# A change to a kernel

A Trainium2 kernel in raw Bass. Each change is traced through the code before it is run; then its result is given, and at the end why.

## The inputs

From the reference program:

~~~python
kernel_name = 'mk_prb_d1_jaxref_r8_47442a'
_drawn_inputs = setup_inputs
def setup_inputs(seed: int=0):
    np.random.seed(seed)
    _w = jnp.asarray
    def _L0_attn_setup():
        import jax, jax.numpy as jnp
        import numpy as np
        B, N, D_MODEL, H = (4, 256, 128, 16)
        key = jax.random.key(seed)
        k1, k2, k3 = jax.random.split(key, 3)
        x = jax.random.normal(k1, (B, N, D_MODEL), dtype=jnp.float32)
        Wqkv = jax.random.normal(k2, (3 * D_MODEL, D_MODEL), dtype=jnp.float32) * 0.02
        bqkv = jnp.zeros((3 * D_MODEL,), dtype=jnp.float32)
        Wo = jax.random.normal(k3, (D_MODEL, D_MODEL), dtype=jnp.float32) * 0.02
        bo = jnp.zeros((D_MODEL,), dtype=jnp.float32)
        return {'x': x, 'Wqkv': Wqkv, 'bqkv': bqkv, 'Wo': Wo, 'bo': bo}
    _L0_attn_in = _L0_attn_setup()
    def _L0_ffn_setup():
        import jax, jax.numpy as jnp
        import numpy as np
        B, S, E, H, NE, TOP_K = (4, 256, 128, 256, 8, 2)
        key = jax.random.key(seed)
        ks = jax.random.split(key, 5)
        s = 0.02
        return {'x': jax.random.normal(ks[0], (B, S, E), jnp.float32), 'w1': jax.random.normal(ks[1], (NE, E, H), jnp.float32) * s, 'b1': jnp.zeros((NE, H), jnp.float32), 'w2': jax.random.normal(ks[2], (NE, H, H), jnp.float32) * s, 'b2': jnp.zeros((NE, H), jnp.float32), 'w3': jax.random.normal(ks[3], (NE, H, E), jnp.float32) * s, 'b3': jnp.zeros((NE, E), jnp.float32), 'gate_w': jax.random.normal(ks[4], (E, NE), jnp.float32) * s, 'gate_b': jnp.zeros((NE,), jnp.float32)}
    _L0_ffn_in = _L0_ffn_setup()
    _d = {'L0_attn_x': _L0_attn_in['x'], 'L0_attn_Wqkv': _L0_attn_in['Wqkv'], 'L0_attn_bqkv': _L0_attn_in['bqkv'], 'L0_attn_Wo': _L0_attn_in['Wo'], 'L0_attn_bo': _L0_attn_in['bo'], 'L0_ffn_w1': _L0_ffn_in['w1'], 'L0_ffn_b1': _L0_ffn_in['b1'], 'L0_ffn_w2': _L0_ffn_in['w2'], 'L0_ffn_b2': _L0_ffn_in['b2'], 'L0_ffn_w3': _L0_ffn_in['w3'], 'L0_ffn_b3': _L0_ffn_in['b3'], 'L0_ffn_gate_w': _L0_ffn_in['gate_w'], 'L0_ffn_gate_b': _L0_ffn_in['gate_b']}
    _x0 = _d['L0_attn_x']
    _d['L0_attn_x'] = jax.random.normal(jax.random.fold_in(jax.random.key(seed), 1), (16, 512, 128), dtype=_x0.dtype)
    del _x0
    return _d
def setup_inputs(seed=0):
    import zlib
    import numpy as np
    out = dict(_drawn_inputs(seed))
    spreads = {'L0_attn_bqkv': (0.0, 0.357),
     'L0_attn_bo': (0.0, 0.1),
     'L0_ffn_b1': (0.0, 0.8),
     'L0_ffn_b2': (0.0, 0.8),
     'L0_ffn_b3': (0.0, 0.334),
     'L0_ffn_gate_b': (0.0, 0.474)}
    factors = {'L0_attn_Wqkv': 8.0,
     'L0_ffn_w1': 8.0,
     'L0_ffn_w2': 8.0,
     'L0_ffn_w3': 8.0,
     'L0_ffn_gate_w': 2.89}
    for name, (base, spread) in spreads.items():
        noise = np.random.default_rng([zlib.crc32(name.encode()), seed]).standard_normal(out[name].shape)
        drawn = base * np.exp(spread * noise) if base else spread * noise
        out[name] = jnp.asarray(drawn.astype(out[name].dtype))
    for name, factor in factors.items():
        out[name] = (out[name] * factor).astype(out[name].dtype)
    return out
~~~

## The kernel

This version passes the check below. Parts that the changes do not touch are left out, as marked.

~~~python
import concourse.bass as bass
from concourse import mybir
from contextlib import ExitStack
F32, BF16, I32, U32 = mybir.dt.float32, mybir.dt.bfloat16, mybir.dt.int32, mybir.dt.uint32
ALU, ACT, AX = mybir.AluOpType, mybir.ActivationFunctionType, mybir.AxisListType
P = 128
HEADS, HD = 16, 8
NB, SEQ, D = 16, 512, 128
CH = SEQ // P
TILES = NB * CH
NE, HID = 8, 256
SPLITS = 3
STACK = SPLITS * SPLITS * HD
SROWS = STACK + SPLITS
QUAD = 4
UNITS = HEADS // QUAD * CH
PAIR, SECOND = 48, 16
VW = PAIR * HEADS // 2
SLOT = 256
ETILES = 72
# ... lines 21 to 27 stand in the diff
EPS = 1e-5
SCALE = 1.0 / float(HD) ** 0.5
def build_block_kernel(nc, x, wq, wk, wv, wo, bq, bk, bv, bo, gate_w, gate_b, wall, ident, tri, iota, prio, out):
    with ExitStack() as ctx:
        def sb(name, shape, dt=F32):
            return ctx.enter_context(nc.sbuf_tensor(name, shape, dt))
        def sem(name):
            return ctx.enter_context(nc.semaphore(name))
        xn = sb("xn", [P, TILES, D])
        wq_s, wk_s, wv_s, wo_s = (sb(n, [P, P]) for n in ("wq_s", "wk_s", "wv_s", "wo_s"))
# ... lines 38 to 51 left out
        qstack = [sb(f"qstack{i}", [P, HEADS, SEQ], BF16) for i in range(2)]
# ... lines 53 to 55 left out
        mx, mr = sb("mx", [P, CH, HEADS]), sb("mr", [P, CH, HEADS])
# ... lines 57 to 59 left out
        rden, att = sb("rden", [P, CH, HEADS]), sb("att", [P, CH, D])
        xres = sb("xres", [P, CH, D])
        attT = ot[:, 0, :]
# ... lines 63 to 88 left out
        col = [flat(ys[k // 4])[:, k % 4 * TILES:(k % 4 + 1) * TILES] for k in range(8)]
        logit, shifted, ex, w_gate = wide[0:4]
        picks, rank = wide[4:6], wide[6]
        sums = xT[0][:, 0:10 * NE].rearrange("p (k m) -> p k m", k=2)
        spare_marks = xT[0][:, 10 * NE:10 * NE + SPARE * NE]
        end, base, first_spare = xT[1][:, 0:NE], xT[1][:, NE:2 * NE], xT[1][:, 2 * NE:3 * NE]
        gathered = [w_e[i][:, 0:2 * CH * D].rearrange("p (k d) -> p k d", d=D) for i in range(2)]
        outbuf = [w_e[2][:, i * CH * D:(i + 1) * CH * D].rearrange("p (c d) -> p c d", d=D) for i in range(2)]
        psS = ctx.enter_context(nc.psum_tensor("psS", [P, 4, 512], F32))
        psM = ctx.enter_context(nc.psum_tensor("psM", [P, 2, 512], F32))
        psV = ctx.enter_context(nc.psum_tensor("psV", [P, 512], F32))
        psX = ctx.enter_context(nc.psum_tensor("psX", [P, 512], F32))
        max_banks = [psM[:, 0, :], psM[:, 1, :], psX[:, :]]
# ... lines 102 to 110 left out
        x_v = x.rearrange("b (p c) d -> b p (c d)", c=CH)
# ... lines 112 to 132 left out
        s_kones, s_spare, s_spared = sem("s_kones"), sem("s_spare"), sem("s_spared")
# ... lines 134 to 136 left out
        s_stack = [[sem(f"s_stack{i}{q}") for q in range(HEADS // QUAD)] for i in range(2)]
        s_vp, s_v = sem("s_vp"), sem("s_v")
        s_mxmm, s_mx, s_mp = sem("s_mxmm"), sem("s_mx"), sem("s_mp")
        s_mt, s_mT, s_mw, s_mrow = sem("s_mt"), sem("s_mT"), sem("s_mw"), sem("s_mrow")
        s_st, s_exp, s_pvu, s_ot = sem("s_st"), sem("s_exp"), sem("s_pvu"), sem("s_ot")
        s_outt, s_rd, s_norm = sem("s_outt"), sem("s_rd"), sem("s_norm")
        s_att, s_attT, s_wo = sem("s_att"), sem("s_attT"), sem("s_wo")
        s_xres, s_xb, s_res = sem("s_xres"), sem("s_xb"), sem("s_res")
# ... lines 145 to 149 left out
        s_h2m, s_h2, s_ym, s_y = sem("s_h2m"), sem("s_h2"), sem("s_ym"), sem("s_y")
        s_gath = [sem(f"s_gath{i}") for i in range(2)]
        s_out = [sem(f"s_out{i}") for i in range(2)]
        AHEAD = 1
        s_half, s_comb = sem("s_half"), sem("s_comb")
# ... lines 155 to 161 stand in the diff
            return [("q", g), ("k", g), ("v", g)]
        AHEAD_OF_MAX = [("turn", 0), ("q", 0), ("k", 0), ("turn", 1), ("v", 0), ("deviation", 1), ("q", 1), ("k", 1),
# ... lines 164 to 169 left out
        BEHIND_MAX = sum([project(g) for g in range(13, NB)], [])
        RUN_UP = AHEAD_OF_MAX + BESIDE_MAX + BEHIND_MAX
        ROUTED = (3, 5, 6, 7, 8, 10)
        RANK_HEAD = 12
# ... lines 174 to 186 stand in the diff
                    steps.append(("slot_turn", t + 2))
# ... lines 188 to 197 stand in the diff
            return 2 * QUAD * (q // 2) + 2 * j + q % 2
# ... lines 199 to 206 stand in the diff
            eng.sem_inc(s_settled, 1)
        def rows_written(eng, g):
            eng.wait_ge(s_rows[g % 2], ROWS * (g // 2 + 1))
        def has_qk(b):
            return b + 3 < NB
        def has_next(b):
            return b + 1 < NB
        SEGMENTS = (0, 1, 2, 3, 4, 8, 12, NB)
        def segment(g):
            return sum(g >= first for first in SEGMENTS[1:-1])
        def scattered_all(eng):
# ... lines 218 to 224 stand in the diff
            return 72 + k // 2
# ... lines 226 to 240 stand in the diff
            for dst, src in ((xn[:, 0:2 * CH, :].rearrange("p (b c) d -> p b (c d)", c=CH), x_v[0:2]),
                             (xn[:, 2 * CH:4 * CH, :].rearrange("p (b c) d -> p b (c d)", c=CH), x_v[2:4])):
                sp.dma_start(dst, src.rearrange("b p k -> p b k")).then_inc(s_x[0], 16)
            for dst, src in ((ident_s[:, :], ident), (wq_s[:, :], wq), (wk_s[:, :], wk), (wv_s[:, :], wv),
                             (wo_s[:, :], wo), (bq_s[:, :], bq), (bk_s[:, :], bk),
# ... lines 246 to 249 left out
                sp.dma_start(dst, src).then_inc(s_const, 16)
            for b in range(4, NB, 2):
                sp.dma_start(xn[:, CH * b:CH * (b + 2), :].rearrange("p (b c) d -> p b (c d)", c=CH),
                             x_v[b:b + 2].rearrange("b p k -> p b k")).then_inc(s_x[b // 4], 16)
# ... lines 254 to 257 left out
            def write_rows(g, pair, par, parts=parts):
                sp.wait_ge(s_part, 8 * (g + 1))
                settle(sp)
                if g >= 2:
                    for q in range(HEADS // QUAD):
                        sp.wait_ge(s_stack[par][q], 32 * pair)
                for i in range(SPLITS):
                    for side in range(2):
                        rows = stack_d[side, par].rearrange("h (d i j) t -> i j (h d) t", i=SPLITS, j=SPLITS)
                        for_part = rows[i] if side == 0 else rows[:, i]
                        sp.dma_start(for_part.rearrange("n p t -> p n t"),
                                     parts[:, side, i, None, :].to_broadcast([P, SPLITS, SEQ])) \
                            .then_inc(s_rows[g % 2], 16)
# ... lines 271 to 283 left out
            def write_max(g, par):
                sp.wait_ge(s_mT, g + 1)
                sp.dma_start(max_d[par], mT[:, :]).then_inc(s_mw, 16)
            def read_max(g, par):
                sp.wait_ge(s_mw, 16 * (g + 1))
                sp.dma_start(qstack[par][STACK:SROWS, :, :],
                             max_d[par].rearrange("(s h) t -> s h t", s=SPLITS)).then_inc(s_mrow, 16)
# ... lines 291 to 330 left out
            def body(b, i, par, moe):
                if has_qk(b):
# ... lines 333 to 336 left out
                if has_next(b):
                    sp.wait_ge(s_v, b + 1)
# ... lines 339 to 347 stand in the diff
                    sp.wait_ge(s_y, AHEAD + PER * (b - MOE0))
                    settle(sp)
                    for t in range(WBUFS):
                        n = PER * (b - MOE0) + t
                        if t < XBUFS:
                            load_rows(n, t)
# ... lines 354 to 375 stand in the diff
                        sp.wait_ge(s_xt, PER * (b - MOE0) + turned + 1)
                        load_rows(PER * (b - MOE0) + turned + XBUFS, turned)
                    if t + WBUFS < PER:
                        settle(sp)
                        e = expert_of(n + WBUFS)
                    sp.wait_ge(s_y, AHEAD + n + 1)
                    if t + WBUFS < PER:
# ... lines 383 to 385 left out
            def store_out(g):
                if has_next(g):
                    sp.wait_ge(s_comb, g + 1)
                else:
                    sp.wait_ge(s_res, AHEAD + NB)
                sp.dma_start(out_v[g], outbuf[g % 2].rearrange("p c d -> p (c d)")).then_inc(s_out[g % 2], 16)
# ... lines 392 to 395 left out
            for i in range(2):
                sp.wait_ge(s_out[i], 16 * NB // 2)
        @block.gpsimd
        def _(pool):
            def split(g, qk_f=qk_f, parts=parts):
# ... lines 401 to 405 left out
                for side, s_f in ((0, s_qf), (1, s_kf)):
# ... lines 407 to 412 left out
                    pool.wait_ge(s_part, at + 1)
# ... lines 414 to 515 left out
            def add_bias(b):
                pool.wait_ge(s_xres, 16 * (b + 1))
# ... lines 518 to 538 left out
            def blank(i):
                link(pool.memset(v_s[i][:, :, :], 0.0))
                pool.memset(pairs(v_s[i])[:, :, HD:PAIR:PAIR - SECOND], 1.0).then_inc(s_ones, 1)
# ... lines 542 to 552 left out
            def body(b, i, par, moe):
                if not moe and b == 0:
# ... lines 555 to 561 stand in the diff
                for u in range(UNITS if not moe else 0):
                    now = UNITS * b + u
                    for t in range(TILES):
                        if scatter_unit(t) == now:
                            paced(now)
# ... lines 567 to 572 stand in the diff
                        if 0 <= now - gather_unit(g) < CH:
                            paced(now)
                            gather(g, now - gather_unit(g))
                    for g in range(NB - 1):
                        if combine_unit(g) == now:
                            paced(now)
                            combine(g)
                    if u == 2 and has_next(b):
                        place_v(b + 1)
                    if u == 6 and has_qk(b):
                        split(b + 3)
                    if u == UNITS // 2:
                        add_bias(b)
                if moe:
                    place_v(b + 1)
                    split(b + 3)
                    add_bias(b)
            batches(body)
        @block.scalar
        def _(act):
# ... lines 593 to 596 left out
            def step(kind, t, b):
                if kind == "pv_last":
                    act.wait_ge(s_pvu, UNITS * (b + 1))
# ... lines 600 to 606 stand in the diff
                    for c in range(2):
                        act.activation(h1[:, c, :], psS[:, 0, c * SLOT:(c + 1) * SLOT], ACT.Gelu,
                                       bias=w_e[t % WBUFS][:, BIAT + c:BIAT + c + 1]).then_inc(s_h1, 1)
                elif kind in ("mid0", "mid1"):
                    n, c = PER * (b - MOE0) + t, int(kind[3])
                    act.wait_ge(s_h2m, 2 * n + c + 1)
                    act.activation(h2[:, c, :], psS[:, MID_BANKS[c], 0:SLOT], ACT.Gelu,
                                   bias=w_e[t % WBUFS][:, BIAT + 2 + c:BIAT + 3 + c]).then_inc(s_h2, 1)
            act.wait_ge(s_const, CONSTANTS)
            def gate_out(i):
# ... lines 617 to 619 left out
                act.activation(gate_T[i % 2], psV[:, :], ACT.Copy).then_inc(s_lt, 1)
            def run_up(kind, g):
                if kind == "deviation":
                    deviation(g)
                elif kind == "turn":
                    act.wait_ge(s_gxt, g + 1)
                    act.activation(turned[g], psS[:, g % 2, :], ACT.Copy).then_inc(s_gx, 1)
                elif kind == "gates":
                    gate_out(g)
                elif kind in ("q", "k"):
                    at, mm, done, bank, bias = (0, s_qp, s_qf, 2, bq_s) if kind == "q" else (1, s_kp, s_kf, 3, bk_s)
                    act.wait_ge(mm, g + 1)
                    if g >= 6:
                        act.wait_ge(s_park_qk[g % 3], 16 * ((g - 3) // 3))
                    dst = first_f[g][:, at, :] if g < 3 else qk_out[g % 3][:, at, :]
                    act.activation(dst, psS[:, bank, :], ACT.Identity, bias=bias[:, 0:1]).then_inc(done, 1)
                elif kind == "v":
# ... lines 637 to 639 left out
                    act.activation(v_outs[(g - 1) % 3] if g else v_f[:, :], psV[:, :], ACT.Copy).then_inc(s_v_f, 1)
            def routing(n):
# ... lines 642 to 644 left out
                else:
                    act.wait_ge(s_rank, 1)
                    for dst, i in ((wide[0], 0), (wide[1], 1), (wide[2], 1)):
                        act.activation(dst, psS[:, i, :], ACT.Copy).then_inc(s_ranked, 1)
# ... lines 649 to 653 left out
            def body(b, i, par, moe):
                for u in range(UNITS):
                    if b == 0 and u == 1:
                        rows_written(act, 1)
                        rows_written(act, 2)
                        act.wait_ge(s_park_qk[2], 16 * 4)
                    if b == 0 and u == UNITS // 2:
# ... lines 661 to 676 stand in the diff
                for c in range(CH):
                    mm = pe.transpose(dst[:, c * P:(c + 1) * P], rows[:, c, :], ident_s[:, :])
                mm.then_inc(done, 1)
            def quarters(dst, lhsT, rhs):
                for n in range(4):
# ... lines 682 to 696 stand in the diff
                pe.wait_ge(s_exp, 2 * UNITS * b + 2 * u + 2)
# ... lines 698 to 704 stand in the diff
                second = q % 2
                for j in range(QUAD):
                    at = PAIR * (QUAD * (q // 2) + j) + second * SECOND
                    mm = pe.matmul(psV[32 * j:32 * (j + 1), :], v_s[par][:, kc, at:at + 32],
                                   probs[:, u % CH, j, :], start=(kc == 0 and not second),
                                   stop=(kc == CH - 1 and bool(second)), tile_position=(0, 32 * j))
                mm.then_inc(s_pvu, 1)
                return mm
            def step(kind, t, b, par, moe=False):
                if kind == "pv_last":
# ... lines 715 to 720 stand in the diff
                    mm.then_inc(s_mt, 1)
                elif kind in ("out0", "out1", "out2", "out3"):
# ... lines 723 to 743 stand in the diff
                    n, w = PER * (b - MOE0) + t, w_e[t % WBUFS]
                    landed = 16 * (PER // XBUFS * (b - MOE0) + t // XBUFS + 1)
                    if kind == "slot_turn":
# ... lines 747 to 749 left out
                        elif t:
                            pe.wait_ge(s_xT, n)
                            pe.wait_ge(s_y, AHEAD + n - 2)
                        for c in range(2):
                            mm = pe.transpose(psS[:, 2, c * P:(c + 1) * P], xs[t % XBUFS][:, c, :], ident_s[:, :])
                        mm.then_inc(s_xt, 1)
                    elif kind == "up":
                        pe.wait_ge(s_w[t % WBUFS], 16 * (PER // WBUFS * (b - MOE0) + t // WBUFS + 1))
# ... lines 758 to 760 left out
                        for c in range(2):
                            mm = pe.matmul(psS[:, 0, c * SLOT:(c + 1) * SLOT], w[:, c * P:(c + 1) * P],
                                           xT[t % 2][:, :], start=True, stop=True)
                        mm.then_inc(s_h1m, 1)
                    elif kind in ("mid0", "mid1"):
# ... lines 766 to 768 left out
                        for k in range(2):
                            if c == 0:
                                pe.wait_ge(s_h1, 2 * n + k + 1)
                            at = W2AT + k * HID + c * P
                            mm = pe.matmul(psS[:, MID_BANKS[c], 0:SLOT], w[:, at:at + P], h1[:, k, :],
                                           start=(k == 0), stop=(k == 1))
                        mm.then_inc(s_h2m, 1)
                    elif kind == "down":
                        pe.wait_ge(s_xT, min(n + 3, PER * (b - MOE0 + 1)))
                        if t:
                            pe.wait_ge(s_y, AHEAD + n)
# ... lines 780 to 790 left out
            def run_up(kind, g):
# ... lines 792 to 806 left out
                elif kind == "v":
# ... lines 808 to 811 left out
                    for c in range(CH):
                        mm = pe.matmul(psV[:, c * P:(c + 1) * P], turned[g][:, c * P:(c + 1) * P], wv_s[:, :],
                                       start=True, stop=True)
                    mm.then_inc(s_vp, 1)
                elif kind == "gates":
# ... lines 817 to 820 left out
                    for j in range(4):
                        mm = pe.matmul(psV[32 * j:32 * (j + 1), :], gw_s[:, :], turned[4 * g + j], start=True,
                                       stop=True, tile_position=(0, 32 * j))
                    mm.then_inc(s_logit, 1)
                elif kind == "logits":
                    pe.wait_ge(s_lt, g + 1)
                    if g == 3:
                        pe.wait_ge(s_gx, NB - 1)
                    for c in range(CH):
                        mm = pe.transpose(logit_bank(g)[:, c * P:(c + 1) * P], gate_T[g % 2][:, c * P:(c + 1) * P],
                                          ident_s[:, :])
                    mm.then_inc(s_ltt, 1)
            for kind, g in AHEAD_OF_MAX:
                run_up(kind, g)
            beside = iter(BESIDE_MAX)
            done = 0
# ... lines 837 to 843 stand in the diff
                if n == 4 * RANK_HEAD + 3:
                    pe.wait_ge(s_cst, 1)
                    pe.wait_ge(s_pick, 1)
                    pe.wait_ge(s_gx, NB)
                    pe.wait_ge(s_lread, NB // 4)
                    for i, m in enumerate((tri_b, ones_b)):
                        mm = pe.matmul(psS[:, i, :], m, pair_b, start=True, stop=True)
                    mm.then_inc(s_rank, 1)
            step("max_turn", None, -1, 1)
            for kind, g in BEHIND_MAX:
                run_up(kind, g)
            pe.wait_ge(s_qf, NB)
            pe.wait_ge(s_kf, NB)
            pe.wait_ge(s_ranked, 3)
# ... lines 858 to 891 stand in the diff
            def link(ins):
                done[0] += 1
                ins.then_inc(s_dve, 1)
                dve.wait_ge(s_dve, done[0])
            dve.sem_inc(s_res, AHEAD)
            dve.sem_inc(s_y, AHEAD)
            for place in s_yst:
                dve.sem_inc(place, 16 * AHEAD)
            def statistics(i):
# ... lines 901 to 913 left out
                dve.scalar_tensor_tensor(out=var, in0=tmp, scalar=1.0 / D, in1=sq, op0=ALU.mult,
                                         op1=ALU.add).then_inc(s_var, 1)
            def normalise(i):
                t0, t1 = TILES // LN_GROUPS * i, TILES // LN_GROUPS * (i + 1)
                dve.wait_ge(s_sd, i + 1)
                link(dve.reciprocal(small[:, 4, t0:t1], small[:, 3, t0:t1]))
                for t in range(t0, t1):
# ... lines 921 to 931 stand in the diff
                dve.tensor_scalar(part[0], mx[:, :, :], -1.0, None, ALU.mult).then_inc(s_mp, 1)
                dve.wait_ge(s_mp, 4 * g + 1)
                dve.scalar_tensor_tensor(out=mr[:, :, :], in0=mx[:, :, :], scalar=-1.0, in1=part[0], op0=ALU.mult,
                                         op1=ALU.subtract).then_inc(s_mp, 1)
                dve.wait_ge(s_mp, 4 * g + 2)
                dve.tensor_copy(part[1], mr[:, :, :]).then_inc(s_mp, 1)
                dve.wait_ge(s_mp, 4 * g + 3)
                dve.tensor_tensor(part[2], mr[:, :, :], part[1], ALU.subtract).then_inc(s_mp, 1)
            def step(kind, t, b, par, moe=False):
                if kind == "max_turn":
                    dve.wait_ge(s_mt, b + 2)
                    if b >= 0:
                        dve.wait_ge(s_mw, 16 * (b + 1))
# ... lines 945 to 952 stand in the diff
                        dve.wait_ge(s_park_v[2], 16 * 5)
                    dve.tensor_tensor(att[:, c, :].rearrange("p (h e) -> p h e", e=HD), src[:, :, 0:HD],
                                      rden[:, c, :, None].to_broadcast([P, HEADS, HD]), ALU.mult).then_inc(s_norm, 1)
                elif kind == "wo":
                    dve.wait_ge(s_wo, b + 1)
                    dve.wait_ge(s_xb, b + 1)
                    if b < MOE1:
                        scattered(b)
                    total = xn[:, CH * b:CH * (b + 1), :]
# ... lines 962 to 968 stand in the diff
                    dve.wait_ge(s_xt, n + 1)
                    dve.tensor_copy(xT[t % 2][:, :], psS[:, 2, 0:SLOT]).then_inc(s_xT, 1)
                elif kind == "down":
                    n = PER * (b - MOE0) + t
                    dve.wait_ge(s_ym, n + 1)
                    dve.wait_ge(s_yst[t % XBUFS], 16 * AHEAD + 16 * (PER // XBUFS * (b - MOE0) + t // XBUFS))
                    w = w_e[t % WBUFS][:, B3AT:B3AT + D]
                    dve.tensor_tensor(ys[t % XBUFS][:, :, :], psS[:, 2, 0:2 * D].rearrange("p (c d) -> p c d", d=D),
                                      w[:, None, :].to_broadcast([P, 2, D]), ALU.add).then_inc(s_y, 1)
            def scattered(b):
                first = SEGMENTS[segment(b)]
                dve.wait_ge(s_scat[segment(b)], 2 * 16 * CH * (SEGMENTS[segment(b) + 1] - first))
            def read_logits(i):
                dve.wait_ge(s_ltt, i + 1)
                for j in range(4):
                    dst = logit[:, NE * CH * (4 * i + j):NE * CH * (4 * i + j + 1)].rearrange("p (c e) -> p c e", e=NE)
                    src = logit_bank(i).rearrange("p (c j e) -> p j c e", c=CH, j=4)[:, j, :, 0:NE]
                    ins = dve.tensor_tensor(dst, src, gb_s[:, None, :].to_broadcast([P, CH, NE]), ALU.add)
                ins.then_inc(s_lread, 1)
            def route(n):
                if n == 0:
                    dve.wait_ge(s_lread, NB // 4)
                    dve.tensor_reduce(col[0], v3(logit), AX.X, ALU.max).then_inc(s_gdve, 1)
                elif n == 1:
                    dve.wait_ge(s_gsum, 1)
                    dve.reciprocal(col[2], col[1]).then_inc(s_gdve, 1)
                else:
# ... lines 996 to 1001 left out
                    else:
                        link(dve.tensor_reduce(col[3], v3(rank), AX.X, ALU.max))
                        dve.tensor_tensor(v3(picks[k]), v3(rank), tok(col[3]), ALU.is_equal).then_inc(s_gdve, 1)
            def place_experts():
                dve.wait_ge(s_ranked, 2)
                tiles, count = sums[:, 0, 0:NE], sums[:, 1, 0:NE]
# ... lines 1008 to 1014 left out
                while n < NE:
                    dve.tensor_copy(sums[:, :, r:r + n], sums[:, :, p:p + n])
                    link(dve.tensor_tensor(sums[:, :, r + n:r + NE], sums[:, :, p + n:p + NE], sums[:, :, p:p + NE - n],
                                           ALU.add))
                    p, r, n = r, (r % (3 * NE)) + NE, 2 * n
                link(dve.tensor_copy(end, sums[:, 0, p:p + NE]))
                link(dve.tensor_tensor(base, end, tiles, ALU.subtract))
                dve.tensor_scalar(base, base, float(SLOT), None, ALU.mult).then_inc(s_base, 1)
# ... lines 1023 to 1034 stand in the diff
                    marks = v3(c[:, 0:n * NE])
                    link(dve.tensor_tensor(marks, iota_s[:, t0:t0 + n, None].to_broadcast([P, n, NE]),
                                           end[:, None, :].to_broadcast([P, n, NE]), ALU.is_ge))
                    link(dve.tensor_reduce(c[:, n * NE:n * NE + n], marks, AX.X, ALU.add))
# ... lines 1039 to 1054 left out
            at, j = spare_j[:, SPARE:SPARE + 1], spare_j[:, 0:SPARE]
            link(dve.tensor_reduce(at, tri_f, AX.X, ALU.add))
            link(dve.tensor_scalar(at, at, -1.0, float(P - 1), ALU.mult, ALU.add))
            link(dve.tensor_scalar(j, iota_s[:, 0:SPARE], float(P), at, ALU.mult, ALU.add))
            for i in range(3):
                read_logits(i)
# ... lines 1061 to 1067 stand in the diff
            dve.wait_ge(s_kones, 1 + 2 * 16)
            step("max_turn", None, -1, 1)
# ... lines 1070 to 1082 stand in the diff
    from concourse.bass_utils import run_bass_kernel_spmd
    get = lambda n: np.asarray(inputs[n])
    x = np.ascontiguousarray(get("L0_attn_x"))
    rows = get("L0_attn_Wqkv").reshape(HEADS, 3, HD, D)
    bias = get("L0_attn_bqkv").reshape(HEADS, 3, HD)
    w1, w2, w3 = get("L0_ffn_w1"), get("L0_ffn_w2"), get("L0_ffn_w3")
# ... lines 1089 to 1095 left out
        b2.reshape(NE, 2, P).transpose(0, 2, 1)], axis=2)
# ... lines 1097 to 1112 left out
~~~

## The check

Each version is built for the chip and then run in the instruction-level simulator with its race detector on. The run must end, and the outputs must be finite and agree with the reference within bounds. A version can fail by a data race, a semaphore race, a deadlock, NaN or inf, wrong values, a read of memory that it has not written, or a refusal by the build. The simulator fills memory that was never written with NaN and refuses most reads of bytes that still belong to an earlier tile.

## Change 1, to the kernel above

~~~diff
--- before.py
+++ after.py
@@ -21,7 +21,7 @@
 SPARE = (ETILES * SLOT - 2 * NB * SEQ) // P
 WCOLS = HID + 2 * HID + 2 * D + D + 4
 W2AT, W3AT, B3AT, BIAT = HID, 3 * HID, 3 * HID + 2 * D, 3 * HID + 3 * D
-MOE0, MOE1, PER = 5, 8, 24
+MOE0, MOE1, PER = 5, 6, 72
 WBUFS, XBUFS = 4, 3
 assert PER % WBUFS == 0 and PER % XBUFS == 0
 assert (MOE1 - MOE0) * PER == ETILES and ETILES * SLOT >= 2 * NB * SEQ + NE * (SLOT - 1)
@@ -155,7 +155,7 @@
         s_weigh = sem("s_weigh")
         s_settled = sem("s_settled")
         MID_BANKS = (1, 3)
-        MAX_UNITS = 15
+        MAX_END = 12
         def quads_of(kind, first, last):
             return [(kind, g) for g in range(first, last)]
         def project(g):
@@ -174,13 +174,12 @@
         ACT_ROUTING = (RUN_UP.index(("q", 8)), RUN_UP.index(("k", 12)))
         def so_far(kind, g, of):
             return sum(k == of for k, _ in RUN_UP[:RUN_UP.index((kind, g))])
-        AUX = ["max_turn", "pv_last", "out0", "out1", "out2", "out3", "att_turn", "wo"]
-        def between(b, moe):
-            aux = [(a, None) for a in AUX if has_next(b) or a != "max_turn"]
-            if not moe:
-                return aux
-            steps = aux[0:2] + [("slot_turn", 0), ("slot_turn", 1), ("up", 0)]
-            aux = aux[2:]
+        CHAIN = {1: ("out0", "out1"), 2: ("out2", "out3"), 3: ("att_turn",), 4: ("wo",)}
+        LAST_CHAIN = ("pv_last", "out0", "out1", "out2", "out3", "att_turn", "wo")
+        def chain(b, u):
+            return CHAIN.get(u, ()) if b else ()
+        def moe_steps():
+            steps = [("pv_last", None), ("slot_turn", 0), ("slot_turn", 1), ("up", 0)]
             for t in range(PER):
                 steps.append(("mid0", t))
                 if t + 2 < PER:
@@ -188,10 +187,26 @@
                 steps.append(("mid1", t))
                 if t + 1 < PER:
                     steps.append(("up", t + 1))
-                if t == 0 or len(aux) >= PER - t:
-                    steps.append(aux.pop(0))
                 steps.append(("down", t))
-            return steps + aux
+            return steps
+        def is_moe(b):
+            return MOE0 <= b < MOE1
+        LEAD = QUAD * CH
+        def max_stream(b, u):
+            if u < MAX_END:
+                g, lo, n, at, last = b + 1, LEAD if b else 0, 4 * HEADS, u, MAX_END
+            else:
+                g, lo, n, at, last = b + 2, 0, LEAD, u - MAX_END, UNITS - MAX_END
+            first, end = (lo + (n - lo) * k // last for k in (at, at + 1))
+            return (g, first, end) if g < NB else (g, 0, 0)
+        FREE_X = LEAD + 5 * (4 * HEADS - LEAD) // MAX_END
+        def max_bank(g, i):
+            return i % 3 if g < 2 or i >= FREE_X else i % 2
+        def same_bank_free(g, i):
+            n = 4 * HEADS * g + i - 1
+            while n >= 0 and max_bank(n // (4 * HEADS), n % (4 * HEADS)) != max_bank(g, i):
+                n -= 1
+            return n + 1
         def pairs(v):
             return v[:, :, :].rearrange("p c (b e) -> p (c b) e", e=PAIR)
         def head(q, j):
@@ -199,8 +214,12 @@
         def quad_heads(q):
             first = 2 * QUAD * (q // 2)
             return slice(first + q % 2, first + 2 * QUAD, 2)
-        def turned_out(c):
+        def turned_out(b, c):
+            if has_next(b):
+                return psX[:, 2 * P * (c % 2):2 * P * (c % 2 + 1)]
             return (psV[:, :], psM[:, 1, :], psM[:, 0, :], psX[:, :])[c]
+        def out_bank(b):
+            return psX[:, :] if has_next(b) else psV[:, :]
         def logit_bank(i):
             return (psM[:, 0, :], psM[:, 1, :], psX[:, :], psS[:, 0, :])[i]
         def settle(eng):
@@ -218,7 +237,7 @@
             for i in range(len(SEGMENTS) - 1):
                 eng.wait_ge(s_scat[i], 2 * 16 * CH * (SEGMENTS[i + 1] - SEGMENTS[i]))
             eng.wait_ge(s_spared, 16 * SPARE)
-        PACE = 7
+        PACE = 9
         def scatter_unit(t):
             return 2 + 70 * t // TILES
         def spare_unit(k):
@@ -226,15 +245,15 @@
         def gather_unit(g):
             return UNITS * MOE1 + PACE * g + 2
         def combine_unit(g):
-            at = max(gather_unit(g) + 7, UNITS * (g + 1) + 1)
-            return at if at % UNITS < 12 else at - at % UNITS + UNITS
+            at = max(gather_unit(g) + 7, UNITS * (g + 1) + 6)
+            return at if at % UNITS < MAX_END - 2 else at - at % UNITS + UNITS
         def stored(b, q):
             return [g for g in range(NB) if isinstance(b, int) and b < NB
                     and max(0, -(-(combine_unit(g) + CH - UNITS * b) // CH)) == q
                     and combine_unit(g) + CH > UNITS * b - CH * (q == 0)]
         def batches(body):
             for b in range(NB):
-                body(b, b // 2, b % 2, MOE0 <= b < MOE1)
+                body(b, b // 2, b % 2, is_moe(b))
         block = ctx.enter_context(nc.Block())
         @block.sync
         def _(sp):
@@ -339,9 +358,6 @@
                     sp.wait_ge(s_park_v[b % 3], 16 * (b // 3 + 1))
                     settle(sp)
                     sp.dma_start(v_f[:, :], v_d[b + 1]).then_inc(s_v_in, 16)
-                sp.wait_ge(s_res, AHEAD + b)
-                sp.dma_start(xres[:, :, :].rearrange("p c d -> p (c d)"),
-                             x_v[bass.ds(b, 1)].rearrange("b p k -> (b p) k")).then_inc(s_xres, 16)
                 if moe:
                     scattered_all(sp)
                     sp.wait_ge(s_etile, 1)
@@ -354,22 +370,22 @@
                         load_weights(expert_of(n), t)
                 if b + 2 < NB:
                     rows_written(sp, b + 2)
-                    for q in range(HEADS // QUAD):
-                        for g in stored(b, q):
-                            store_out(g)
-                        if q == HEADS // QUAD - 1 and has_next(b):
-                            write_max(b + 1, 1 - par)
-                            read_max(b + 1, 1 - par)
+                for q in range(HEADS // QUAD):
+                    for g in stored(b, q) if has_next(b) else ():
+                        store_out(g)
+                    if b + 2 < NB:
                         sp.wait_ge(s_st, 2 * UNITS * b + 2 * CH * (q + 1))
+                    if q == 2 and has_next(b):
+                        write_max(b + 1, 1 - par)
+                        read_max(b + 1, 1 - par)
+                    if b + 2 < NB:
                         read_rows(par, q)
-                        if q == 2 and has_qk(b):
-                            write_rows(b + 3, i + (par + 3) // 2, 1 - par)
-                elif has_next(b):
-                    for q in range(HEADS // QUAD):
-                        for g in stored(b, q):
-                            store_out(g)
-                    write_max(b + 1, 1 - par)
-                    read_max(b + 1, 1 - par)
+                    if q == 0:
+                        sp.wait_ge(s_res, AHEAD + b)
+                        sp.dma_start(xres[:, :, :].rearrange("p c d -> p (c d)"),
+                                     x_v[bass.ds(b, 1)].rearrange("b p k -> (b p) k")).then_inc(s_xres, 16)
+                    if q == 2 and has_qk(b):
+                        write_rows(b + 3, i + (par + 3) // 2, 1 - par)
                 for t in range(PER if moe else 0):
                     n = PER * (b - MOE0) + t
                     for turned in range(0 if t == 0 else t + 2, min(t + 3, PER - XBUFS)):
@@ -555,7 +571,6 @@
                     route()
                     pool.wait_ge(s_slots, 1)
                     pool.wait_ge(s_zset, 1)
-                    pool.wait_ge(s_spare, 1)
                 if b == MOE1:
                     for n in range(XBUFS):
                         pool.wait_ge(s_yst[n], 16 * AHEAD + 16 * ETILES // XBUFS)
@@ -567,6 +582,8 @@
                             scatter(t)
                     for k in range(SPARE):
                         if spare_unit(k) == now:
+                            if k == 0:
+                                pool.wait_ge(s_spare, 1)
                             paced(now)
                             scatter_spare(k)
                     for g in range(NB):
@@ -600,7 +617,7 @@
                     act.activation(ot[:, 1, :], psV[:, :], ACT.Copy).then_inc(s_ot, 1)
                 elif kind == "att_turn":
                     act.wait_ge(s_att, b + 1)
-                    act.activation(attT, psV[:, :], ACT.Copy).then_inc(s_attT, 1)
+                    act.activation(attT, out_bank(b), ACT.Copy).then_inc(s_attT, 1)
                 elif kind == "up":
                     n = PER * (b - MOE0) + t
                     act.wait_ge(s_h1m, n + 1)
@@ -661,16 +678,24 @@
                         act.wait_ge(s_park_qk[0], 16 * 5)
                     for half in range(2):
                         act.wait_ge(s_st, 2 * UNITS * b + 2 * u + half + 1)
-                        if u >= CH and half == 0:
+                        if UNITS * b + u >= CH and half == 0:
                             act.wait_ge(s_pvu, UNITS * b + u - CH + 1)
                         act.activation(probs[:, u % CH, 2 * half:2 * half + 2, :],
                                        psS[:, 2 * half:2 * half + 2, :], ACT.Exp, scale=SCALE).then_inc(s_exp, 1)
+                    if u == 0 and b and not is_moe(b - 1):
+                        step("pv_last", None, b - 1)
+                    for kind in chain(b, u):
+                        step(kind, None, b - 1)
                     if u == UNITS // 2:
                         act.wait_ge(s_pvu, UNITS * b + u)
+                        if b:
+                            act.wait_ge(s_wo, b)
                         act.activation(ot[:, 0, :], psV[:, :], ACT.Copy).then_inc(s_ot, 1)
-                for kind, t in between(b, moe):
+                for kind, t in moe_steps() if moe else ():
                     step(kind, t, b)
             batches(body)
+            for kind in LAST_CHAIN:
+                step(kind, None, NB - 1)
         @block.tensor
         def _(pe):
             def turn_rows(dst, rows, done):
@@ -682,15 +707,17 @@
                     mm = pe.matmul(dst[32 * n:32 * (n + 1), :], lhsT[:, 32 * n:32 * (n + 1)], rhs,
                                    start=True, stop=True, tile_position=(0, 32 * n))
                 return mm
-            def max_tiles(g, pair, par, first, last):
+            def max_tiles(g, first, last):
                 for i in range(first, last):
                     q, c = i // (QUAD * CH), i % CH
-                    h = head(q, i // CH % QUAD)
+                    h, par = head(q, i // CH % QUAD), g % 2
                     if i % (QUAD * CH) == 0:
-                        pe.wait_ge(s_stack[par][q], 32 * (pair + 1))
-                    if i >= 3:
-                        pe.wait_ge(s_mx, 4 * HEADS * g + i - 2)
-                    quarters(max_banks[i % 3], qstack[par][0:STACK, h, c * P:(c + 1) * P],
+                        pe.wait_ge(s_stack[par][q], 32 * (g // 2 + 1))
+                    if same_bank_free(g, i):
+                        pe.wait_ge(s_mx, same_bank_free(g, i))
+                    if g >= 2 and max_bank(g, i) == 2 and i < FREE_X + 3:
+                        pe.wait_ge(s_res, AHEAD + g - 1)
+                    quarters(max_banks[max_bank(g, i)], qstack[par][0:STACK, h, c * P:(c + 1) * P],
                              kstack[par][0:STACK, h, :]).then_inc(s_mxmm, 1)
             def pv_unit(b, par, u):
                 q, kc = u // CH, u % CH
@@ -698,7 +725,8 @@
                 if u == UNITS // 2:
                     pe.wait_ge(s_ot, 2 * b + 1)
                 if u == 0:
-                    pe.wait_ge(s_res, AHEAD + b)
+                    if b:
+                        pe.wait_ge(s_ot, 2 * b)
                     pe.wait_ge(s_v, b + 1)
                     if b == 0:
                         pe.wait_ge(s_v_f, NB)
@@ -715,6 +743,8 @@
                     pv_unit(b, par, UNITS - 1)
                 elif kind == "max_turn":
                     pe.wait_ge(s_mp, 4 * (b + 2))
+                    if b >= 0:
+                        pe.wait_ge(s_res, AHEAD + b)
                     settle(pe)
                     for c in range(CH):
                         mm = pe.transpose(psMT[0:SPLITS * HEADS, c * P:(c + 1) * P], mparts[:, c, :], ident_b[:, :])
@@ -723,21 +753,24 @@
                     c = int(kind[3])
                     if c == 0:
                         pe.wait_ge(s_ot, 2 * b + 2)
-                    elif c == 1 and has_next(b):
-                        pe.wait_ge(s_mx, 4 * HEADS * (b + 2))
-                    elif c == 3 and has_next(b):
-                        pe.wait_ge(s_mT, b + 2)
-                    dst = turned_out(c)
+                    if has_next(b):
+                        if c == 0:
+                            pe.wait_ge(s_mT, b + 2)
+                        elif c == 2:
+                            pe.wait_ge(s_norm, CH * b + 2)
+                    elif c == 3:
+                        pe.wait_ge(s_res, AHEAD + b)
+                    dst = turned_out(b, c)
                     for q in range(HEADS // QUAD // 2):
                         mm = pe.transpose(dst[:, q * P:(q + 1) * P], ot[:, q, c * P:(c + 1) * P], ident_s[:, :])
                     mm.then_inc(s_outt, 1)
                 elif kind == "att_turn":
                     pe.wait_ge(s_norm, CH * (b + 1))
-                    turn_rows(psV[:, :], att, s_att)
+                    turn_rows(out_bank(b), att, s_att)
                 elif kind == "wo":
                     pe.wait_ge(s_attT, b + 1)
                     for c in range(CH):
-                        mm = pe.matmul(psV[:, c * P:(c + 1) * P], attT[:, c * P:(c + 1) * P], wo_s[:, :],
+                        mm = pe.matmul(out_bank(b)[:, c * P:(c + 1) * P], attT[:, c * P:(c + 1) * P], wo_s[:, :],
                                        start=True, stop=True)
                     mm.then_inc(s_wo, 1)
                 else:
@@ -837,7 +870,7 @@
             for n in range(4 * HEADS):
                 if n < 3:
                     pe.wait_ge(s_lread, n + 1)
-                max_tiles(0, 0, 0, n, n + 1)
+                max_tiles(0, n, n + 1)
                 while done < (n + 1) * len(BESIDE_MAX) // (4 * HEADS):
                     run_up(*next(beside))
                     done += 1
@@ -858,34 +891,35 @@
             pe.wait_ge(s_mT, 1)
             def body(b, i, par, moe):
                 pe.wait_ge(s_mrow, 16 * (b + 1))
-                tiles = [min(4 * HEADS, 4 * HEADS * u // MAX_UNITS) for u in range(UNITS + 1)]
                 for u in range(UNITS):
                     q, kc = u // CH, u % CH
-                    cuts = [min(tiles[u] + n, tiles[u + 1]) for n in range(3)] + [tiles[u + 1]]
+                    g, first, last = max_stream(b, u)
+                    cuts = [min(first + n, last) for n in range(3)] + [last]
                     for half in range(2):
-                        if u == 0 and half == 1:
-                            if moe:
-                                pe.wait_ge(s_y, AHEAD + PER * (b - MOE0))
-                            elif b >= MOE1:
-                                pe.wait_ge(s_y, AHEAD + ETILES)
-                        if u:
+                        if u == 0 and half == 1 and MOE0 < b <= MOE1:
+                            pe.wait_ge(s_y, AHEAD + PER * (b - MOE0))
+                        if b or u:
                             pe.wait_ge(s_exp, 2 * UNITS * b + 2 * u + half - 1)
                         for j in range(2 * half, 2 * half + 2):
                             h = head(q, j)
                             mm = quarters(psS[:, j, :], kstack[par][0:SROWS, h, kc * P:(kc + 1) * P],
                                           qstack[par][0:SROWS, h, :])
                         mm.then_inc(s_st, 1)
-                        if u == 0 and half == 0 and b:
-                            pe.wait_ge(s_norm, CH * b)
-                        if has_next(b):
-                            max_tiles(b + 1, i + (par + 1) // 2, 1 - par, cuts[half], cuts[half + 1])
+                        max_tiles(g, cuts[half], cuts[half + 1])
                     if u:
                         pv_unit(b, par, u - 1)
-                    if has_next(b):
-                        max_tiles(b + 1, i + (par + 1) // 2, 1 - par, cuts[2], cuts[3])
-                for kind, t in between(b, moe):
+                    elif b and not is_moe(b - 1):
+                        pv_unit(b - 1, 1 - par, UNITS - 1)
+                    max_tiles(g, cuts[2], cuts[3])
+                    for kind in chain(b, u):
+                        step(kind, None, b - 1, 1 - par)
+                    if u == MAX_END and has_next(b):
+                        step("max_turn", None, b, par)
+                for kind, t in moe_steps() if moe else ():
                     step(kind, t, b, par, moe)
             batches(body)
+            for kind in LAST_CHAIN:
+                step(kind, None, NB - 1, (NB - 1) % 2)
         @block.vector
         def _(dve):
             done = [0]
@@ -921,11 +955,11 @@
                     ins = dve.tensor_scalar(xn[:, t, :], xn[:, t, :], small[:, 0, t:t + 1], small[:, 4, t:t + 1],
                                             ALU.subtract, ALU.mult)
                 ins.then_inc(s_xn, 1)
-            def max_unit(g, h):
-                for c in range(CH):
-                    dve.wait_ge(s_mxmm, 4 * HEADS * g + CH * h + c + 1)
-                    col = head(h // QUAD, h % QUAD)
-                    dve.reduce_max(mx[:, c, col:col + 1], max_banks[(CH * h + c) % 3], AX.X).then_inc(s_mx, 1)
+            def max_tiles(g, first, last):
+                for i in range(first, last):
+                    dve.wait_ge(s_mxmm, 4 * HEADS * g + i + 1)
+                    col = head(i // (QUAD * CH), i // CH % QUAD)
+                    dve.reduce_max(mx[:, i % CH, col:col + 1], max_banks[max_bank(g, i)], AX.X).then_inc(s_mx, 1)
             def split_max(g):
                 part = [mparts[:, :, HEADS * i:HEADS * (i + 1)] for i in range(SPLITS)]
                 dve.wait_ge(s_mx, 4 * HEADS * (g + 1))
@@ -945,8 +979,8 @@
                     dve.tensor_copy(mT[:, :], psMT[0:SPLITS * HEADS, :]).then_inc(s_mT, 1)
                 elif kind in ("out0", "out1", "out2", "out3"):
                     c = int(kind[3])
-                    src = turned_out(c)[:, 0:2 * P].rearrange("p (h e) -> p h e", e=SECOND)
-                    dve.wait_ge(s_outt, CH * b + c + 1)
+                    src = turned_out(b, c)[:, 0:2 * P].rearrange("p (h e) -> p h e", e=SECOND)
+                    dve.wait_ge(s_outt, CH * b + (c // 2 * 2 + 2 if has_next(b) else c + 1))
                     dve.reciprocal(rden[:, c, :], src[:, :, HD]).then_inc(s_rd, 1)
                     dve.wait_ge(s_rd, CH * b + c + 1)
                     if b == 0 and c == 0:
@@ -962,7 +996,7 @@
                     if not has_next(b):
                         dve.wait_ge(s_out[b % 2], 16 * (b // 2))
                         total = outbuf[b % 2]
-                    dve.tensor_tensor(total, psV[:, :].rearrange("p (c d) -> p c d", d=D),
+                    dve.tensor_tensor(total, out_bank(b).rearrange("p (c d) -> p c d", d=D),
                                       xres[:, :, :], ALU.add).then_inc(s_res, 1)
                 elif kind == "slot_turn":
                     n = PER * (b - MOE0) + t
@@ -1023,12 +1057,15 @@
                 dve.wait_ge(s_base, 1)
                 link(dve.tensor_tensor(first_spare, sums[:, 1, p:p + NE], count, ALU.subtract))
                 link(dve.tensor_tensor(first_spare, base, first_spare, ALU.subtract))
+            def find_spares():
+                count = sums[:, 1, 0:NE]
                 marks, j = v3(spare_marks), spare_j[:, 0:SPARE]
                 link(dve.tensor_tensor(marks, j[:, :, None].to_broadcast([P, SPARE, NE]),
                                        first_spare[:, None, :].to_broadcast([P, SPARE, NE]), ALU.is_ge))
                 link(dve.tensor_tensor(marks, marks, count[:, None, :].to_broadcast([P, SPARE, NE]), ALU.mult))
                 link(dve.tensor_reduce(xT[1][:, 3 * NE:3 * NE + SPARE], marks, AX.X, ALU.add))
                 dve.tensor_tensor(spare[:, :], xT[1][:, 3 * NE:3 * NE + SPARE], j, ALU.add).then_inc(s_spare, 1)
+            def find_experts():
                 c = stats[:, :, :].rearrange("p t k -> p (t k)")
                 for t0 in range(0, ETILES, ETILES // 2):
                     n = ETILES // 2
@@ -1061,7 +1098,7 @@
             for h in range(HEADS):
                 if h == 2:
                     read_logits(3)
-                max_unit(0, h)
+                max_tiles(0, CH * h, CH * (h + 1))
                 if h in ROUTED:
                     route(ROUTED.index(h))
             split_max(0)
@@ -1070,13 +1107,22 @@
             place_experts()
             def body(b, i, par, moe):
                 for u in range(UNITS):
-                    if has_next(b):
-                        max_unit(b + 1, u)
-                if has_next(b):
-                    split_max(b + 1)
-                for kind, t in between(b, moe):
+                    if u == MAX_END and has_next(b):
+                        split_max(b + 1)
+                    max_tiles(*max_stream(b, u))
+                    for kind in chain(b, u):
+                        step(kind, None, b - 1, 1 - par)
+                    if u == MAX_END and has_next(b):
+                        step("max_turn", None, b, par)
+                    if (b, u) == (1, 6):
+                        find_spares()
+                    if (b, u) == (2, 6):
+                        find_experts()
+                for kind, t in moe_steps() if moe else ():
                     step(kind, t, b, par, moe)
             batches(body)
+            for kind in LAST_CHAIN:
+                step(kind, None, NB - 1, (NB - 1) % 2)
 def kernel(**inputs):
     import numpy as np
     import concourse.bacc as bacc
~~~

### Trace

1. Hunks in order.
- Constants: `MOE0, MOE1, PER = 5, 6, 72`. `MAX_END`, `CHAIN`, `LAST_CHAIN`, `moe_steps`, `max_stream`, `max_bank` and `same_bank_free` replace `between`.
- `turned_out` and `out_bank` use psX instead of psV/psM, except for the last batch. `PACE` becomes 9 and `combine_unit` changes.
- SP: the xres load, max write/read, row reads and stores are reordered.
- Pool: the `s_spare` wait moves.
- ACT, PE and DVE: batch b-1's output chain runs inside batch b (units 0 to 4). Max tiles of b+2 start in units 12 to 15. The max turn sits at unit 12.
- DVE: `find_spares` is at (1,6) and `find_experts` at (2,6).

2. Constants. 1*72 = 72 = ETILES, 72%4 = 0 and 72%3 = 0, so both asserts hold. `moe_steps` issues each slot_turn once (0, 1, then t+2 up to 71), and ups 0 to 71.

3. Max stream. For b=0, units 0..11 give g=1, tiles 64k//12: 0-5, ..., 58-64. Units 12..15 give g=2, tiles 0-16. For b=7, unit 0 gives g=8 tiles 16-20, unit 5 gives 36-40, unit 11 gives 60-64, unit 12 gives g=9 tiles 0-4. For b=14 the lead has g=16 and is empty. PE and DVE call the same function, and `s_mxmm`/`s_mx` count in the same order.

4. Does a max tile overwrite an unread bank? `same_bank_free` scans back to the last tile on that bank and returns its index plus one. For g=2, i=0 (bank 0) it finds g=1, i=63 (63%3=0), so it waits `s_mx` 128. With g=0 and i<3 it returns 0, and `s_lread` covers those. Closed.

5. psX has four users: max bank 2, psMT, the out transposes, and att/wo.
- With g>=2, bank 2 is allowed only from FREE_X = 16+20 = 36. The first such tile is 38, in unit 5, and it meets `i < FREE_X + 3` with `s_res` AHEAD+b, the wo of b-1.
- At unit 12 the lead tiles use banks 0 and 1 only, and max_turn waits `s_mp` 4(b+2), which follows every read of g=b+1, plus `s_res`.
- The old out3 waited for `s_mT`, which suggests psMT lies in psX. The new out0 waits `s_mT` b'+2 before writing there.
- For g=1, bank 2 tiles come after `pe.wait_ge(s_mT, 1)`.
No overlap is left among them.

6. out0 and out1 share psX. Can DVE read half 0 while PE writes half 1? That would be a bank × quadrant collision, as the PSUM page of the Trainium skill says. DVE waits `c // 2 * 2 + 2`: for c=0 that is two transposes, and for c=2 four. PE's out2 waits `s_norm` CH*b'+2, both earlier reads. att_turn waits all four norms, wo waits `s_attT`, and the DVE wo waits `s_wo`.

7. psV. pv_unit(b-1, 15) runs in unit 0 of b, and ACT's pv_last waits `s_pvu` 16b. pv_unit(b,0) in unit 1 waits `s_ot` 2b. After a MoE batch, pv_last already ran in `moe_steps`, and both engines skip it through `not is_moe(b - 1)`. At b=0, `s_v_f` NB guards the run-up use.

8. ot and attT. att_turn writes ot[:,0] in unit 3, after all four transposes read it (they precede `s_att`). The unit 8 copy for b rewrites ot[:,0] while wo of b-1 reads attT? The added `act.wait_ge(s_wo, b)` covers that. ot[:,1] is rewritten in unit 0 of the next batch, after `s_pvu`, which PE reaches after its transposes.

9. psS across batches. For b>0, u=0 the S matmul waits `s_exp` 32b-1 and then 32b, the last exps. probs slot reuse waits `s_pvu` 16b+u-3, across the boundary too. After MoE, at b=6, half 1 waits `s_y` AHEAD+72 for bank 2. Banks 0, 1 and 3 were drained by ACT as h1/h2; the printed down lines omit their h2 wait, and those lines are unchanged. Entering MoE, PE's pv_last waits `s_exp` for unit 15 before slot_turn writes bank 2.

10. mx reuse. split_max(b+1) reads mx before the lead tiles of b+2 write it. Its waits `s_mp` 4g+1 to 4g+3 close both reads of mx. DVE rewrites mT in max_turn only after `s_mw` 16(b+1).

11. qstack. Lead tiles of b+2 wait `s_stack[par][0]`, filled by read_rows(par,0) after `s_st` 32b+8, by which time S of quad 0 is done. SP reaches that without needing unit 12. SP's write_max(b+1) waits `s_mT` b+2, produced at unit 12, while SP waits only for S through unit 11 (32b+24). Quad 3 rows follow at q=3 and are first needed by max tile 48, in unit 8 of b+1. write_rows(b+3) waits all four stacks of b+1, issued in b-1. No cycle.

12. xres. SP waits `s_res` AHEAD+b, the wo of b-1 in unit 4 of b, and then loads. Pool add_bias(b) runs at unit 8, and wo(b) needs `s_xb` in the next batch. In MoE batch 5 the load precedes the expert loop. No cycle.

13. Scatters. The last tile's unit is 2+4410//64 = 70, and spares take 72 to 79, below 80 where batch 5 starts. wo(4) needs segment 4 (tiles 16 to 31, last unit 35) at unit 84. `find_spares` at DVE unit 22 precedes the `s_spare` wait at 72; `find_experts` at 38 precedes SP's `s_etile` wait. Their inputs `sums`, `end`, `first_spare` sit in xT, which the printed steps rewrite only in MoE; uses of `stats` in omitted lines stay unseen. Where `s_slots` is produced is omitted as well.

14. Combines. Gathers start at 98+9g. Combine units are 105, 114, 128, 132, 144, 150, 160, 168, 177, 192, 195, 208, 214, 230, 246. Each precedes gather(g+2): combine(13)=230 is before 233, and combine(9)=192 before 197. wo(14) is at unit 244, before 246. `stored` places each once: g=0 has 109, so b=7, q=0; g=13 has 234, so b=14, q=3; g=14 has 250, so b=15. The loop skips b=15 now, but the removed branches did too; the tail at lines 392 to 395 is omitted, and the set left to it is still {14, 15}.

15. SP could block on `s_comb` ahead of work that pool needs? At q=3 the combine is at unit 5 to 8. Its wo is at unit 4 or earlier, and xres and v_f of that batch were already issued. Closed.

16. Last batch. `LAST_CHAIN` runs pv_last, outs on psV, psM1, psM0, psX, with out3 behind `s_res` AHEAD+15. out0 waits `s_ot` 32. psM reads ended before max_turn of b=14 through `s_mp`. att_turn and wo use psV after the norms and `s_attT`.

17. Weighing: no certain or possible fault appears in printed lines. The riskiest access is the shared psX, closed by `s_norm` CH*b+2, the paired `s_outt` wait and `s_res` AHEAD+g-1 for tile 38. What remains is omitted aliasing and pool waits. The forecast is a pass.

Verdict before the run: it passes the check (chance of passing: 85 in 100).

### Result

The version passed the check. It also gave the right result on a Trainium2 chip.

## Why change 1 passed

A near version failed with a data race:

~~~text
PsumBankConflict: PSUM bank conflict (core 0): DVE READ(psX) and the earlier PE WRITE(psX) both use PSUM bank 7, partitions 0-31, and nothing orders them: the earlier instruction is PE instruction #1170 and engine DVE is only synchronized with PE instructions through #1168.
Prior Instruction I-7512 :  PE Matmult out=[dt.float32@psX_set+384:[[512, 128], [1, 128]]] in=[dt.float32@ident_s_set:[[128, 128], [1, 128]], dt.float32@ot_set+640:[[1024, 128], [1, 128]]] start_tensor_calc=True stop_tensor_calc=True is_transpose=True tile_size=(128, 128) tile_position=(0, 0)  update:S[s_outt]++1
[cut]
~~~

From that version to this one:

~~~diff
--- before.py
+++ after.py
@@ -372,5 +372,5 @@
                     rows_written(sp, b + 2)
                 for q in range(HEADS // QUAD):
-                    for g in stored(b, q):
+                    for g in stored(b, q) if has_next(b) else ():
                         store_out(g)
                     if b + 2 < NB:
@@ -757,6 +757,6 @@
                         if c == 0:
                             pe.wait_ge(s_mT, b + 2)
-                        elif c >= 2:
-                            pe.wait_ge(s_norm, CH * b + c - 1)
+                        elif c == 2:
+                            pe.wait_ge(s_norm, CH * b + 2)
                     elif c == 3:
                         pe.wait_ge(s_res, AHEAD + b)
@@ -981,5 +981,5 @@
                     c = int(kind[3])
                     src = turned_out(b, c)[:, 0:2 * P].rearrange("p (h e) -> p h e", e=SECOND)
-                    dve.wait_ge(s_outt, CH * b + c + 1)
+                    dve.wait_ge(s_outt, CH * b + (c // 2 * 2 + 2 if has_next(b) else c + 1))
                     dve.reciprocal(rden[:, c, :], src[:, :, HD]).then_inc(s_rd, 1)
                     dve.wait_ge(s_rd, CH * b + c + 1)
~~~

The change moves the four parts of batch b-1's turned output from four banks into the two halves of one bank: `psX[:, 2 * P * (c % 2):2 * P * (c % 2 + 1)]`. PE writing one half while DVE reads the other is the easiest break. The PSUM page supplies the rule: two engines may not access the same bank and quadrant at once, even at disjoint columns.

DVE's `(c // 2 * 2 + 2 if has_next(b) else c + 1)` holds out0's reads until out1 is also written. On PE, `elif c == 2: pe.wait_ge(s_norm, CH * b + 2)` holds out2 until both earlier halves are read.

The near version waited `s_outt` `CH * b + c + 1`, so out0's read needed only out0's transpose. Its message names a PE write at `psX_set+384` from `ot_set+640`. Column 384 is the second 128-column block of the upper half, and 640 = 512 + 128 is `ot[:, 1, ...]` at c = 1, so the write is out1's last transpose. DVE was synchronized only through #1168, and the write is #1170. The DVE instruction is not printed; it is likely out0's `reciprocal`.

That version's PE wait `CH * b + c - 1` also let out2 write after one norm, while c = 1 could still be read. No message shows this second pair.

The last batch uses four separate banks, so `c + 1` is enough there.

The trace in hindsight. The forecast was right. Step 6 decided it: it asked whether DVE can read half 0 while PE writes half 1, and closed it with the paired `s_outt` wait and `s_norm` CH*b'+2. The near version failed at exactly that pair. One count is false: step 5 says that psX has four users, but `logit_bank(2)` is psX too, in the run-up. The `s_lread` waits that step 4 names cover that use, so the forecast does not change.

Step 5 inferred from the old out3 wait that psMT lies in psX. Step 9 left the h2 wait of "down" unseen, step 13 the producer of `s_slots` and the uses of `stats`, and step 14 the tail of stores. The simulator pass and the right result on the chip show no failure from those left-out lines in the runs made.

To carry over. When outputs that had separate PSUM banks are moved into halves of one bank, check that the reader waits for every write of the round in that bank, and that the next round's first write waits for every read, since disjoint columns do not separate two engines.
